# A change to a kernel

A Trainium2 kernel in raw Bass. Each change is traced through the code before it is run; then its result is given, and at the end why.

## The inputs

From the reference program:

~~~python
kernel_name = 'mk_conv_preact_d1_conv_nhwc768_9e1717'
_drawn_inputs = setup_inputs
def setup_inputs(seed: int = 0):
    np.random.seed(seed)
    _w = jnp.asarray
    def _rec_inputs():
        import jax
        import jax.numpy as jnp
        _gk = jax.random.key(seed)
        x = -0.0001538 + 1 * jax.random.normal(jax.random.fold_in(_gk, 1), (8, 32, 32, 768), jnp.float32)
        return x
    x = _rec_inputs()
    def _L0_conv_setup():
        import jax, jax.numpy as jnp
        import numpy as np
        B, Hs, Ws, DIM = (8, 32, 32, 768)
        NH, HD = (12, 64)
        def get_rel_pos(size, rel_pos):
            coords = jnp.arange(size)[:, None] - jnp.arange(size)[None, :] + (size - 1)
            return rel_pos[coords]
        key = jax.random.key(seed)
        ks = jax.random.split(key, 7)
        inv = 1.0 / np.sqrt(DIM)
        return {'x': jax.random.normal(ks[0], (B, Hs, Ws, DIM), jnp.float32), 'qkv_w': jax.random.normal(ks[1], (3 * DIM, DIM), jnp.float32) * inv, 'qkv_b': jax.random.normal(ks[2], (3 * DIM,), jnp.float32) * 0.02, 'proj_w': jax.random.normal(ks[3], (DIM, DIM), jnp.float32) * inv, 'proj_b': jax.random.normal(ks[4], (DIM,), jnp.float32) * 0.02, 'rel_pos_h': jax.random.normal(ks[5], (2 * Hs - 1, HD), jnp.float32) * 0.02, 'rel_pos_w': jax.random.normal(ks[6], (2 * Ws - 1, HD), jnp.float32) * 0.02}
    _L0_conv_all = _L0_conv_setup()
    _L0_conv_in = {k: v for k, v in _L0_conv_all.items() if k in ('qkv_w', 'qkv_b', 'proj_w', 'proj_b', 'rel_pos_h', 'rel_pos_w', )}
    del _L0_conv_all
    return {
        "x": x,
        "L0_conv_qkv_w": _L0_conv_in["qkv_w"],
        "L0_conv_qkv_b": _L0_conv_in["qkv_b"],
        "L0_conv_proj_w": _L0_conv_in["proj_w"],
        "L0_conv_proj_b": _L0_conv_in["proj_b"],
        "L0_conv_rel_pos_h": _L0_conv_in["rel_pos_h"],
        "L0_conv_rel_pos_w": _L0_conv_in["rel_pos_w"],
    }
def setup_inputs(seed=0):
    import zlib
    import numpy as np
    out = dict(_drawn_inputs(seed))
    spreads = {}
    factors = {'L0_conv_qkv_b': 2.739,
     'L0_conv_proj_b': 2.841,
     'L0_conv_rel_pos_h': 3.294,
     'L0_conv_rel_pos_w': 2.838}
    for name, (base, spread) in spreads.items():
        noise = np.random.default_rng([zlib.crc32(name.encode()), seed]).standard_normal(out[name].shape)
        drawn = base * np.exp(spread * noise) if base else spread * noise
        out[name] = jnp.asarray(drawn.astype(out[name].dtype))
    for name, factor in factors.items():
        out[name] = (out[name] * factor).astype(out[name].dtype)
    return out
~~~

## The kernel

This version passes the check below. Parts that the changes do not touch are left out, as marked.

~~~python
from contextlib import ExitStack
import numpy as np
import concourse.bass as bass
from concourse import mybir
F32 = mybir.dt.float32
F32R = mybir.dt.float32r
ACT = mybir.ActivationFunctionType
ALU = mybir.AluOpType
AX_X = mybir.AxisListType.X
P = 128
B, HS, WS, C = 8, 32, 32, 768
T = HS * WS
HALF = T // 2
NH, D = 12, 64
NPAIR = NH // 2
NIT = B * NPAIR
CB = C // P
KB = T // P
NREL = 2 * HS - 1
GROUP = C // 32
PER_GROUP = GROUP // CB
EPS = 1e-5
SCALE = float(D) ** -0.5
def positive(value):
    return not isinstance(value, int) or value > 0
def words(ap):
    return ap.bitcast(F32)
def project_qkv(nc, x_t, w_t, bias_cols, group_mean, qk_hi, qk_lo, v_rows):
    QK = 2 * CB
    VN = C // 2
    VG = 2 * (HALF // P)
    NG = QK + VG
    BANKS, SLOTS = 5, 4
    with ExitStack() as ctx:
        sb = lambda name, shape, dt: ctx.enter_context(nc.sbuf_tensor(name, shape, dt))
        sem = lambda name: ctx.enter_context(nc.semaphore(name))
        w_hi = sb("w_hi", [P, CB, 3 * C], F32R)
        w_lo = sb("w_lo", [P, CB, 3 * C], F32R)
        x_hi = sb("x_hi", [P, 2, CB, HALF], F32R)
        x_lo = sb("x_lo", [P, 2, CB, HALF], F32R)
        x_raw = sb("x_raw", [P, CB, T], F32)
        out_slots = sb("out_slots", [P, SLOTS * (2 * HALF + VN)], F32)
        out_hi, out_lo = (out_slots[:, i * SLOTS * HALF:(i + 1) * SLOTS * HALF].rearrange("p (s t) -> p s t", s=SLOTS) for i in range(2))
        out_v = out_slots[:, 2 * SLOTS * HALF:].rearrange("p (s t) -> p s t", s=SLOTS)
        W_PART = 2 * C
        w_stage = [out_slots[:, i * W_PART:(i + 1) * W_PART].rearrange("p (k n) -> p k n", k=2) for i in range(3)]
        bias = sb("bias", [P, QK], F32)
        mean4 = sb("mean4", [P, P], F32)
        stats = sb("stats", [P, 2 * CB, 6], F32)
        moments = sb("moments", [P, 2], F32)
        gmean = sb("gmean", [P, 2], F32)
        shift = sb("shift", [P, 2], F32)
        spread = sb("spread", [P, 2], F32)
        gvar = sb("gvar", [P, 2], F32)
        std = sb("std", [P, 2], F32)
        rstd = sb("rstd", [P, 2], F32)
        ps = ctx.enter_context(nc.psum_tensor("ps_qkv", [P, BANKS, HALF], F32))
        ps_stat = ctx.enter_context(nc.psum_tensor("ps_stat", [P, HALF], F32))
        consts_in = sem("p1_consts_in")
        w_in = [sem(f"w_in{i}") for i in range(3)]
        w_hi_done = sem("w_hi_done")
        w_lo_done = [sem(f"w_lo_done{i}") for i in range(3)]
        x0_in = [sem(f"x0_in{i}") for i in range(2)]
        x_in = sem("x_in")
        dve_step = sem("dve_step")
        part_mean, gmean_ps, part_var, gvar_ps = sem("part_mean"), sem("gmean_ps"), sem("part_var"), sem("gvar_ps")
        var_ready, std_ready = sem("var_ready"), sem("std_ready")
        x_normed, x_hi_done, x_lo_done = sem("x_normed"), sem("x_hi_done"), sem("x_lo_done")
        group_done = sem("group_done")
        hi_out, lo_out = sem("hi_out"), sem("lo_out")
        v_out = sem("v_out")
        qk_stored = [sem(f"qk_stored{i}") for i in range(SLOTS)]
        v_stored = [sem(f"v_stored{i}") for i in range(SLOTS)]
        block = ctx.enter_context(nc.Block())
        W_PARTS = 3 * CB // 2
        def w_part(tensor, c):
            return tensor[:, 2 * (c // 3):2 * (c // 3) + 2, (c % 3) * C:(c % 3 + 1) * C]
        def w_on_pool(c):
            return c in (2, 5, 6)
        @block.sync
        def _(sp):
            sp.dma_start(bias[:, :], bias_cols).then_inc(consts_in, 16)
            sp.dma_start(mean4[:, :], group_mean).then_inc(consts_in, 16)
            x0 = x_t[0].rearrange("(p k) t -> p k t", k=CB)
            for c in range(2):
                ks = slice(c * CB // 2, (c + 1) * CB // 2)
                sp.dma_start(x_raw[:, ks, :], x0[:, ks, :]).then_inc(x0_in[c], 16)
            w_rows = w_t.rearrange("(p k) n -> p k n", k=CB)
            for c in range(W_PARTS):
                if c >= 3:
                    sp.wait_ge(w_lo_done[c % 3], c // 3)
                sp.dma_start(w_stage[c % 3], w_part(w_rows, c)).then_inc(w_in[c % 3], 16)
            def image(i, last):
                for h in range(2):
                    n = 2 * i + h
                    for g in range(QK):
                        sp.wait_ge(lo_out, n * QK + g + 1)
                        rows = slice((g % CB) * P, (g % CB + 1) * P)
                        cols = slice(h * HALF, (h + 1) * HALF)
                        s = g % SLOTS
                        sp.dma_start(qk_hi[g // CB][i, rows, cols], out_hi[:, s, :]).then_inc(qk_stored[s], 16)
                        sp.dma_start(qk_lo[g // CB][i, rows, cols], out_lo[:, s, :]).then_inc(qk_stored[s], 16)
                        if h == 0 and g == 1 and not last:
                            sp.wait_ge(x_lo_done, 2 * i + 2)
                            sp.dma_start(x_raw[:, :, :], x_t[i + 1].rearrange("(p k) t -> p k t", k=CB)).then_inc(x_in, 16)
                    for g in range(VG):
                        sp.wait_ge(v_out, VG + n * VG + g + 1)
                        kb, c = h * (HALF // P) + g // 2, g % 2
                        dst = v_rows[i, c * (NPAIR // 2):(c + 1) * (NPAIR // 2), :, kb, :].rearrange("j p d -> p j d")
                        sp.dma_start(dst, out_v[:, g % SLOTS, :].rearrange("p (j d) -> p j d", d=P)).then_inc(v_stored[g % SLOTS], 16)
            image(0, False)
            with sp.Fori(1, B - 1) as i:
                image(i, False)
            image(B - 1, True)
            for s in range(SLOTS):
                sp.wait_ge(qk_stored[s], 32 * 2 * B * QK // SLOTS)
                sp.wait_ge(v_stored[s], 16 * 2 * B * VG // SLOTS)
        @block.scalar
        def _(act):
            act.sem_inc(v_out, VG)
            def deviation(i):
                act.wait_ge(var_ready, i + 1)
                nc.scalar.activation(std[:, :], gvar[:, :], ACT.Sqrt).then_inc(std_ready, 1)
            def split_hi(n, h):
                act.wait_ge(x_normed, n + 1)
                nc.scalar.activation(x_hi[:, h], x_raw[:, :, h * HALF:(h + 1) * HALF], ACT.Identity).then_inc(x_hi_done, 1)
            def image(i, last):
                split_hi(2 * i + 1, 1)
                for h in range(2):
                    n = 2 * i + h
                    if h == 1 and not last:
                        split_hi(2 * i + 2, 0)
                    for g in range(QK):
                        s = g % SLOTS
                        if positive(32 * (n * (QK // SLOTS) + g // SLOTS)):
                            act.wait_ge(qk_stored[s], 32 * (n * (QK // SLOTS) + g // SLOTS))
                        act.wait_ge(group_done, n * NG + g + 1)
                        nc.scalar.activation(out_hi[:, s, :].bitcast(F32R), ps[:, g % BANKS, :], ACT.Identity,
                                             bias=bias[:, g:g + 1]).then_inc(hi_out, 1)
                    for g in range(VG):
                        if g == 5 and h == 0 and not last:
                            deviation(i + 1)
                        if positive(16 * (n * (VG // SLOTS) + g // SLOTS)):
                            act.wait_ge(v_stored[g % SLOTS], 16 * (n * (VG // SLOTS) + g // SLOTS))
                        act.wait_ge(group_done, n * NG + QK + g + 1)
                        nc.scalar.activation(out_v[:, g % SLOTS, :], ps[:, (QK + g) % BANKS, 0:VN],
                                             ACT.Identity).then_inc(v_out, 1)
            for c in range(W_PARTS):
                act.wait_ge(w_in[c % 3], 16 * (c // 3 + 1))
                nc.scalar.activation(w_part(w_hi, c), w_stage[c % 3], ACT.Identity,
                                     scale=SCALE if c % 3 == 1 else 1.0).then_inc(w_hi_done, 1)
                if c == 4:
                    deviation(0)
                if c == 5:
                    split_hi(0, 0)
            image(0, False)
            with act.Fori(1, B - 1) as i:
                image(i, False)
            image(B - 1, True)
        @block.gpsimd
        def _(pool):
            for c in filter(w_on_pool, range(W_PARTS)):
                pool.wait_ge(w_hi_done, c + 1)
                nc.gpsimd.tensor_tensor(w_part(w_lo, c), w_stage[c % 3], words(w_part(w_hi, c)),
                                        ALU.subtract).then_inc(w_lo_done[c % 3], 1)
        @block.vector
        def _(dve):
            dve.wait_ge(consts_in, 32)
            nc.vector.tensor_scalar(bias[:, CB:QK], bias[:, CB:QK], SCALE, None, ALU.mult).then_inc(dve_step, 1)
            def split_w_lo(parts):
                for c in parts:
                    dve.wait_ge(w_hi_done, c + 1)
                    nc.vector.scalar_tensor_tensor(w_part(w_lo, c), w_stage[c % 3], SCALE if c % 3 == 1 else 1.0,
                                                   words(w_part(w_hi, c)), ALU.mult, ALU.subtract).then_inc(w_lo_done[c % 3], 1)
            STEPS = 2 * CB + 6
            def statistics(i):
                base = 1 + i * STEPS
                first = isinstance(i, int) and i == 0
                if not first:
                    dve.wait_ge(x_in, 16 * i)
                for j in range(2 * CB):
                    if first and j % CB == 0:
                        dve.wait_ge(x0_in[j // CB], 16)
                    nc.vector.bn_stats(stats[:, j, :], x_raw[:, j // 2, (j % 2) * HALF:(j % 2 + 1) * HALF]).then_inc(dve_step, 1)
                dve.wait_ge(dve_step, base + 2 * CB)
                nc.vector.memset(spread[:, :], 0.0)
                nc.vector.bn_aggr(moments[:, :], stats[:, :, :].rearrange("p a b -> p (a b)")).then_inc(part_mean, 1)
            def group_variance(i):
                base = 1 + i * STEPS + 2 * CB
                dve.wait_ge(gmean_ps, i + 1)
                nc.vector.tensor_copy(gmean[:, :], ps_stat[:, 0:2]).then_inc(dve_step, 1)
                dve.wait_ge(dve_step, base + 1)
                nc.vector.tensor_tensor(shift[:, :], moments[:, :], gmean[:, :], ALU.subtract).then_inc(dve_step, 1)
                dve.wait_ge(dve_step, base + 2)
                nc.vector.tensor_tensor(spread[:, :], shift[:, :], shift[:, :], ALU.mult).then_inc(dve_step, 1)
                dve.wait_ge(dve_step, base + 3)
                nc.vector.tensor_tensor(spread[:, 1:2], spread[:, 0:1], moments[:, 1:2], ALU.add).then_inc(part_var, 1)
            def reciprocal_deviation(i):
                base = 1 + i * STEPS + 2 * CB + 3
                dve.wait_ge(gvar_ps, i + 1)
                nc.vector.tensor_scalar(gvar[:, :], ps_stat[:, 0:2], EPS, None, ALU.add).then_inc(var_ready, 1)
                dve.wait_ge(std_ready, i + 1)
                nc.vector.reciprocal(rstd[:, :], std[:, :]).then_inc(dve_step, 3)
            def normalise(n, h, i):
                dve.wait_ge(dve_step, 1 + (i + 1) * STEPS)
                if positive((n - 1) * NG):
                    dve.wait_ge(group_done, (n - 1) * NG)
                xh = x_raw[:, :, h * HALF:(h + 1) * HALF]
                nc.vector.tensor_scalar(xh, xh, gmean[:, 0:1], rstd[:, 1:2], ALU.subtract, ALU.mult).then_inc(x_normed, 1)
                dve.wait_ge(x_hi_done, n + 1)
                nc.vector.tensor_tensor(x_lo[:, h], xh, words(x_hi[:, h]), ALU.subtract).then_inc(x_lo_done, 1)
            def image(i, last):
                normalise(2 * i + 1, 1, i)
                for h in range(2):
                    n = 2 * i + h
                    if h == 1 and not last:
                        normalise(2 * i + 2, 0, i + 1)
                    for g in range(QK):
                        s = g % SLOTS
                        if h == 0 and g == 6 and not last:
                            statistics(i + 1)
                        if h == 0 and g == 11 and not last:
                            group_variance(i + 1)
                        dve.wait_ge(hi_out, n * QK + g + 1)
                        nc.vector.scalar_tensor_tensor(out_lo[:, s, :].bitcast(F32R), ps[:, g % BANKS, :], bias[:, g:g + 1],
                                                       out_hi[:, s, :], ALU.add, ALU.subtract).then_inc(lo_out, 1)
                    if h == 0 and not last:
                        reciprocal_deviation(i + 1)
            statistics(0)
            split_w_lo((0, 1))
            group_variance(0)
            split_w_lo((3,))
            reciprocal_deviation(0)
            split_w_lo((4,))
            normalise(0, 0, 0)
            split_w_lo((7, 8))
            image(0, False)
            with dve.Fori(1, B - 1) as i:
                image(i, False)
            image(B - 1, True)
        @block.tensor
        def _(pe):
            def group_average(done, ready, col, i):
                pe.wait_ge(ready, i + 1)
                nc.tensor.matmul(ps_stat[:, 0:2], mean4[:, :], col, start=True, stop=True).then_inc(done, 1)
            def image(i, last):
                for h in range(2):
                    n = 2 * i + h
                    pe.wait_ge(x_lo_done, n + 1)
                    for g in range(NG):
                        if BANKS <= g < BANKS + QK:
                            pe.wait_ge(lo_out, n * QK + g - BANKS + 1)
                        else:
                            before = g - BANKS - QK if g >= BANKS else g - BANKS
                            pe.wait_ge(v_out, VG + n * VG + before + 1)
                        if g < QK:
                            out = ps[:, g % BANKS, :]
                            cols = slice(g * P, (g + 1) * P)
                            for k in range(CB):
                                a = [(w_hi, x_hi), (w_hi, x_lo), (w_lo, x_hi)]
                                for j, (w, x) in enumerate(a):
                                    last_mm = nc.tensor.matmul(out, w[:, k, cols], x[:, h, k, :],
                                                               start=(k == 0 and j == 0), stop=(k == CB - 1 and j == 2))
                        else:
                            t, c = (g - QK) // 2, (g - QK) % 2
                            out = ps[:, g % BANKS, 0:VN]
                            toks = slice(t * P, (t + 1) * P)
                            cols = slice(2 * C + c * VN, 2 * C + (c + 1) * VN)
                            for k in range(CB):
                                a = [(x_hi, w_hi), (x_hi, w_lo), (x_lo, w_hi)]
                                for j, (x, w) in enumerate(a):
                                    last_mm = nc.tensor.matmul(out, x[:, h, k, toks], w[:, k, cols],
                                                               start=(k == 0 and j == 0), stop=(k == CB - 1 and j == 2))
                        last_mm.then_inc(group_done, 1)
                        if h == 0 and not last and g == QK - 2:
                            group_average(gmean_ps, part_mean, moments[:, :], i + 1)
                        if h == 0 and not last and g == QK + 2:
                            group_average(gvar_ps, part_var, spread[:, 0:2], i + 1)
            pe.wait_ge(consts_in, 32)
            group_average(gmean_ps, part_mean, moments[:, :], 0)
            group_average(gvar_ps, part_var, spread[:, 0:2], 0)
            for i in range(3):
                pe.wait_ge(w_lo_done[i], 3)
            image(0, False)
            with pe.Fori(1, B - 1) as i:
                image(i, False)
            image(B - 1, True)
def attend(nc, qk_hi, qk_lo, v_pairs, rel_tables, one_hots, identity, rel_scratch, den_scratch, rec_scratch, o_pairs,
           proj_w_t, wp_hi, wp_lo):
    q_hi_d, k_hi_d = qk_hi
    q_lo_d, k_lo_d = qk_lo
    SLOTS = 4
    with ExitStack() as ctx:
        sb = lambda name, shape, dt: ctx.enter_context(nc.sbuf_tensor(name, shape, dt))
        pb = lambda name, shape: ctx.enter_context(nc.psum_tensor(name, shape, F32))
        sem = lambda name: ctx.enter_context(nc.semaphore(name))
        two = lambda name, shape, dt: [sb(f"{name}{i}", shape, dt) for i in range(2)]
        q_hi = two("q_hi", [P, 2, T], F32R)
        q_lo = two("q_lo", [P, 2, T], F32R)
        q_max = two("q_max", [P, 2, T], F32R)
        k_hi = two("k_hi", [P, 2, T], F32R)
# ... lines 302 to 307 left out
        rel = sb("rel", [P, T], F32)
        prob = sb("prob", [P, 2, SLOTS, T], F32)
        prob_sum = sb("prob_sum", [P, 2, T], F32)
        raw = sb("raw", [P, T], F32)
# ... lines 312 to 325 left out
        h_rows = [slice(D, D + HS), slice(0, HS)]
        w_rows = [slice(D + HS, P), slice(HS, D)]
        max_row = [slice(D, D + 1), slice(0, 1)]
        ones_rows = sem("ones_rows")
# ... lines 330 to 347 left out
        SCORES = 2 * KB
        TILES = 2 * 2 * KB
        TILE_AT = ((), (), (4, 5, 6, 7)) + 3 * ((0, 2, 3, 5, 6, 7),) + ((0, 2, 4, 6, 7), (0, 2, 4, 5, 6))
        PER_STEP = [len(at) for at in TILE_AT]
        FIRST_TILE = [sum(PER_STEP[:kb]) for kb in range(KB)]
        MEMSETS = 7
        CONSTS_OUT = 5
        def pairs(engine, pair):
            for n in range(3):
                pair(n, n % 2)
            with engine.Fori(1, NIT // 2 - 2) as j:
                pair(2 * j + 1, 1)
                pair(2 * j + 2, 0)
            for n in range(NIT - 3, NIT):
                pair(n, n % 2)
        def rel_rows(n, s, e, axis):
            if axis == 0:
                return rel[h_rows[e], :], q_hi[s][h_rows[e], e, :], q_lo[s][h_rows[e], e, :]
            high, low = (x[s][w_rows[e], e, :].rearrange("p (h w) -> p h w", w=WS) for x in (q_hi, q_lo))
            return rel[w_rows[e], :].rearrange("p (w h) -> p h w", h=HS), high, low
        def rel_low(engine, n, s, e, axis):
            raw_rows, high, low = rel_rows(n, s, e, axis)
            engine.wait_ge(rel_hi_done[e], 2 * n + axis + 1)
            engine.tensor_tensor(low, raw_rows, words(high), ALU.subtract).then_inc(rel_lo_done[e], 1)
        def before(n, end):
            return not isinstance(n, int) or n < end
        @block.sync
        def _(sp):
            def load_qp(n):
                for part, src in enumerate((q_hi_d, q_lo_d)):
                    sp.dma_start(words(qp[own[part], :, :]), src[n].rearrange("(e p) t -> p e t", e=2)).then_inc(qp_in, 16)
            load_qp(0)
            sp.wait_ge(memsets, 1)
# ... lines 381 to 386 left out
            def load_high(n, s):
                for e in range(2):
                    for dst, src in ((q_hi, q_hi_d), (k_hi, k_hi_d)):
                        sp.dma_start(words(dst[s][own[e], e, :]), src[n][own[e], :]).then_inc(hi_in, 16)
            def load_low(n, s):
                for dst, src in ((q_lo, q_lo_d), (k_lo, k_lo_d)):
                    for e in range(2):
                        sp.dma_start(words(dst[s][own[e], e, :]), src[n][own[e], :]).then_inc(lo_v_in, 16)
            def load_v(n, s):
                sp.dma_start(v[s][:, :, :], v_pairs[n]).then_inc(lo_v_in, 16)
            def store_offs(n, s):
                for e in range(2):
                    sp.wait_ge(offs_out, 8 * n + 4 * (e + 1))
                    sp.dma_start(rel_scratch[s, e], offs[:, e, :]).then_inc(offs_stored, 16)
            def load_rel(n, s):
                sp.wait_ge(offs_stored, 32 * (n + 1))
                for a, rows in enumerate((h_rows, w_rows)):
                    for e in range(2):
                        src = bass.AP(rel_scratch.tensor, ((2 * s + e) * P + a * D) * T, [[T, HS], [T + WS, HS], [1, WS]])
                        sp.dma_start(rel[rows[e], :].rearrange("p (a b) -> p a b", b=WS), src).then_inc(rel_in, 16)
            def load_max_rows(n, s):
                sp.wait_ge(max_t_done, n + 1)
                for e in range(2):
                    dst = words(q_max[s][max_row[e], e, :]).rearrange("p (a b) -> p a b", b=P)
                    sp.dma_start(dst, words(mx_t[e * KB:(e + 1) * KB, :])).then_inc(max_rows_in, 16)
            def reshape_denominators(n):
                sp.wait_ge(den_out, n + 1)
# ... lines 414 to 421 left out
                for e in range(2):
                    src = bass.AP(rec_scratch.tensor, e * T, [[0, D], [1, T]])
                    sp.dma_start(rec[own[e], :], src).then_inc(rec_in, 16)
            def store_o(n):
                sp.wait_ge(o_done, n + 1)
                sp.dma_start(o_pairs[n], o[:, :]).then_inc(o_stored, 16)
# ... lines 428 to 441 left out
            def pair(n, s):
# ... lines 443 to 457 left out
                if before(n, NIT - 2):
                    for e in range(2):
                        sp.wait_ge(rel_lo_done[e], 2 * (n + 2))
                if isinstance(n, int):
                    k = wp_part[n]
                    if k > 0:
# ... lines 464 to 475 left out
            sp.wait_ge(o_stored, 16 * NIT)
        @block.gpsimd
        def _(pool):
            def low_rows(n, s, axis):
                rel_low(pool, n, s, 1, axis)
                pool.wait_ge(rel_lo_done[1], 2 * n + axis + 1)
            nc.gpsimd.memset(offs[:, 0, 0:P], 0.0).then_inc(memsets, 1)
            nc.gpsimd.memset(ones[:, :], 1.0).then_inc(memsets, 1)
            for s in range(2):
                nc.gpsimd.memset(words(k_lo[s][:, :, :]), 0.0).then_inc(memsets, 1)
                nc.gpsimd.memset(words(q_max[s][:, :, :]), 0.0).then_inc(memsets, 1)
            nc.gpsimd.memset(mx[:, :], 0.0).then_inc(memsets, 1)
            pool.wait_ge(memsets, MEMSETS)
            low_rows(0, 0, 0)
            low_rows(0, 0, 1)
            def pair(n, s):
                for kb in range(1, KB):
                    if kb in (3, 4) and before(n, NIT - 1):
                        pool.wait_ge(sums[0], (KB - 1) * n + kb - 1)
                        low_rows(n + 1, 1 - s, kb - 3)
                    pool.wait_ge(exp_done, SCORES * n + 2 * kb + 1)
                    if kb == 1:
                        if positive(n):
                            pool.wait_ge(den_done, n)
                        nc.gpsimd.tensor_tensor(prob_sum[:, 0, :], prob[:, 0, 0, :], prob[:, 0, 1, :], ALU.add).then_inc(sums[0], 1)
                    else:
                        pool.wait_ge(sums[0], (KB - 1) * n + kb - 1)
                        nc.gpsimd.tensor_tensor(prob_sum[:, 0, :], prob_sum[:, 0, :], prob[:, 0, kb % SLOTS, :],
                                                ALU.add).then_inc(sums[0], 1)
            pairs(pool, pair)
        @block.scalar
        def _(act):
            act.wait_ge(consts_in, 16 * 7)
            nc.scalar.activation(table_hi[:, :], offs[:, 0, 0:P], ACT.Identity).then_inc(consts_out, 1)
            for s in range(2):
                for e in range(2):
                    nc.scalar.activation(k_hi[s][own[1 - e], e, :], rel[own[1 - e], :], ACT.Identity).then_inc(consts_out, 1)
            act.wait_ge(tables_done, 1)
            def copy_offs(n, chunks=range(4)):
                for c in chunks:
                    e, half = c // 2, c % 2
                    act.wait_ge(offs_done, 4 * n + c + 1)
                    if half == 0 and positive(n):
                        act.wait_ge(offs_stored, 32 * n)
                    cols = slice(half * HALF, (half + 1) * HALF)
                    nc.scalar.activation(offs[own[0], e, cols], aux[own[0], cols], ACT.Identity).then_inc(offs_out, 1)
                    nc.scalar.activation(offs[own[1], e, :].rearrange("p (w h) -> p h w", h=HS)[:, half * HS // 2:(half + 1) * HS // 2, :],
                                         aux[own[1], cols].rearrange("p (h w) -> p h w", w=WS), ACT.Identity).then_inc(offs_out, 1)
            def rel_high(n, s):
                act.wait_ge(rel_in, 64 * (n + 1))
                for axis in range(2):
                    raw_rows, high, _ = rel_rows(n, s, 1, axis)
                    nc.scalar.activation(high, raw_rows, ACT.Identity).then_inc(rel_hi_done[1], 1)
            def copy_q(n, s):
                act.wait_ge(hi_in, 16 * 4 * (n + 1))
                for e in range(2):
                    nc.scalar.activation(q_max[s][own[e], e, :], words(q_hi[s][own[e], e, :]), ACT.Identity).then_inc(q_copied, 1)
            def copy_output(n):
                act.wait_ge(pv_done, KB * (n + 1))
                if positive(n):
                    act.wait_ge(o_done, n)
                nc.scalar.activation(raw[:, :], ps_o[:, :], ACT.Identity).then_inc(raw_out, 1)
            def copy_denominators(n):
                act.wait_ge(den_done, n + 1)
                if positive(n):
                    act.wait_ge(den_stored, 16 * n)
                nc.scalar.activation(den[:, :], aux[:, :], ACT.Identity).then_inc(den_out, 1)
            copy_offs(0)
            copy_offs(1)
            rel_high(0, 0)
            copy_q(0, 0)
            def exp(n, kb, e):
                act.wait_ge(s_done, SCORES * n + 2 * kb + e + 1)
                if positive(KB * n + kb - SLOTS + 1):
                    act.wait_ge(pv_done, KB * n + kb - SLOTS + 1)
                    summed = max(kb - SLOTS, 1) if kb >= SLOTS else kb - SLOTS + 1
                    act.wait_ge(sums[e], (KB - 1) * n + summed)
                nc.scalar.activation(prob[:, e, kb % SLOTS, :], ps_s[:, e, :], ACT.Exp).then_inc(exp_done, 1)
            def pair(n, s):
                for kb in range(KB):
# ... lines 556 to 567 left out
                    if kb == 3 and before(n, NIT - 1):
                        copy_q(n + 1, 1 - s)
                    if kb == 5 and isinstance(n, int):
                        k = wp_part[n]
                        act.wait_ge(wp_in, 16 * (k + 1))
                        nc.scalar.activation(wp_hi[:, k, :], wp_raw[:, :], ACT.Identity).then_inc(wp_hi_done, 1)
            pairs(act, pair)
            copy_output(NIT - 1)
            copy_denominators(NIT - 1)
        @block.vector
        def _(dve):
            dve.wait_ge(consts_out, 1)
            nc.vector.tensor_tensor(table_lo[:, :], offs[:, 0, 0:P], words(table_hi[:, :]), ALU.subtract).then_inc(tables_done, 1)
            dve.wait_ge(memsets, MEMSETS)
            for s in range(2):
                for e in range(2):
                    nc.vector.memset(words(k_lo[s][max_row[e], e, :]), 1.0).then_inc(ones_rows, 1)
            def split_rel(n, s):
                dve.wait_ge(rel_in, 64 * (n + 1))
                if positive(SCORES * (n - 1)):
                    dve.wait_ge(s_done, SCORES * (n - 1))
                for axis in range(2):
                    raw_rows, high, _ = rel_rows(n, s, 0, axis)
                    nc.vector.tensor_copy(high, raw_rows).then_inc(rel_hi_done[0], 1)
                for axis in range(2):
                    rel_low(dve, n, s, 0, axis)
            def row_max(n, t):
                dve.wait_ge(tile_done, TILES * n + t + 1)
                if t == 0 and positive(n):
                    dve.wait_ge(max_ready, n)
                nc.vector.reduce_max(half_max[:, t:t + 1], aux[:, (t % 2) * HALF:(t % 2 + 1) * HALF], AX_X).then_inc(max_done, 1)
            def negate_max(n):
                dve.wait_ge(max_done, TILES * (n + 1))
                if positive(n):
                    dve.wait_ge(max_t_ps, n)
                nc.vector.reduce_max(mx[:, 0:2 * KB], half_max[:, :].rearrange("p (t h) -> p t h", h=2), AX_X).then_inc(max_ready, 1)
                dve.wait_ge(max_t_ps, n + 1)
                if positive(n):
                    dve.wait_ge(max_rows_in, 32 * n)
                nc.vector.tensor_scalar(mx_t[:, :], aux[0:2 * KB, 0:P], -1.0, None, ALU.mult).then_inc(max_t_done, 1)
            def add(n, kb):
                dve.wait_ge(exp_done, SCORES * n + 2 * kb + 2)
                if kb == 1:
                    if positive(n):
                        dve.wait_ge(den_done, n)
                    nc.vector.tensor_tensor(prob_sum[:, 1, :], prob[:, 1, 0, :], prob[:, 1, 1, :], ALU.add).then_inc(sums[1], 1)
                else:
                    dve.wait_ge(sums[1], (KB - 1) * n + kb - 1)
                    nc.vector.tensor_tensor(prob_sum[:, 1, :], prob_sum[:, 1, :], prob[:, 1, kb % SLOTS, :],
                                            ALU.add).then_inc(sums[1], 1)
            def invert_denominators(n):
                dve.wait_ge(den_in, 16 * (n + 1))
                if positive(n):
                    dve.wait_ge(rec_stored, 16 * n)
                nc.vector.reciprocal(rec_cols[:, :], den_cols[:, :]).then_inc(rec_small, 1)
            def normalise(n):
                dve.wait_ge(rec_in, 32 * (n + 1))
                dve.wait_ge(raw_out, n + 1)
                if positive(n):
                    dve.wait_ge(o_stored, 16 * n)
                nc.vector.tensor_tensor(o[:, :], raw[:, :], rec[:, :], ALU.mult).then_inc(o_done, 1)
            split_rel(0, 0)
            for u in range(2 * KB):
# ... lines 631 to 634 left out
            def pair(n, s):
# ... lines 636 to 642 left out
                for kb in range(1, KB):
                    tiles = range(FIRST_TILE[kb], FIRST_TILE[kb] + PER_STEP[kb]) if before(n, NIT - 1) else ()
                    for t in tiles[:-1]:
                        row_max(n + 1, t)
# ... lines 647 to 650 left out
                    if kb == 4 and positive(n):
                        invert_denominators(n - 1)
                    if kb == 6 and isinstance(n, int):
                        k = wp_part[n]
                        dve.wait_ge(wp_hi_done, k + 1)
                        nc.vector.tensor_tensor(wp_lo[:, k, :], wp_raw[:, :], words(wp_hi[:, k, :]),
                                                ALU.subtract).then_inc(wp_lo_done, 1)
                if before(n, NIT - 1):
                    negate_max(n + 1)
# ... lines 660 to 664 left out
            normalise(NIT - 1)
        @block.tensor
        def _(pe):
            def offsets(n, chunks=range(4)):
                pe.wait_ge(qp_in, 32 * (n + 1))
                for c in chunks:
                    e, half = c // 2, c % 2
                    cols = slice(half * HALF, (half + 1) * HALF)
                    if c < 2:
                        if positive(n - 1):
                            pe.wait_ge(max_t_done, n - 1)
                        elif isinstance(n, int) and n == 1:
                            pe.wait_ge(offs_out, 8)
                    else:
                        pe.wait_ge(offs_out, 8 * n + 2 * (c - 1))
                    nc.tensor.matmul(aux[:, cols], table_hi[:, :], qp[:, e, cols], start=True, stop=False)
                    nc.tensor.matmul(aux[:, cols], table_lo[:, :], qp[:, e, cols], start=False, stop=True).then_inc(offs_done, 1)
            def max_tile(n, s, t):
                e, qb, half = t // (2 * KB), t // 2 % KB, t % 2
# ... lines 684 to 691 left out
                if t % (2 * KB) == 0:
                    pe.wait_ge(rel_hi_done[e], 2 * (n + 1))
                mm = nc.tensor.matmul(aux[:, half * HALF:(half + 1) * HALF], q_hi[s][:, e, qb * P:(qb + 1) * P],
                                      k_hi[s][:, e, half * HALF:(half + 1) * HALF], start=True, stop=True)
                mm.then_inc(tile_done, 1)
            def transpose_max(n):
                pe.wait_ge(max_ready, n + 1)
                nc.tensor.transpose(aux[:, 0:P], mx[:, :], ident[:, :]).then_inc(max_t_ps, 1)
            def scores(n, s, e, kb, j):
                keys = slice(kb * P, (kb + 1) * P)
# ... lines 702 to 712 left out
                for half in range(2):
                    cols = slice(half * HALF, (half + 1) * HALF)
                    mm = nc.tensor.matmul(ps_s[:, e, cols], k[s][:, e, keys], q[s][:, e, cols],
                                          start=(j == 0), stop=(j == 2))
                if j == 2:
                    mm.then_inc(s_done, 1)
            def values(n, s, kb):
                pe.wait_ge(exp_done, SCORES * n + 2 * kb + 2)
                for half in range(2):
                    for e in range(2):
                        cols = slice(half * HALF, (half + 1) * HALF)
                        mm = nc.tensor.matmul(ps_o[own[e], cols], v[s][:, kb, own[e]], prob[:, e, kb % SLOTS, cols],
                                              start=(kb == 0), stop=(kb == KB - 1))
                mm.then_inc(pv_done, 1)
            def denominators(n):
                if before(n, NIT - 3):
                    pe.wait_ge(offs_out, 8 * (n + 4))
                if before(n, NIT - 1):
                    pe.wait_ge(max_t_done, n + 2)
                for e in range(2):
                    pe.wait_ge(sums[e], (KB - 1) * (n + 1))
                for half in range(2):
                    for e in range(2):
                        cols = slice(half * HALF, (half + 1) * HALF)
                        mm = nc.tensor.matmul(aux[own[e], cols], ones[:, :], prob_sum[:, e, cols], start=True, stop=True)
                mm.then_inc(den_done, 1)
            pe.wait_ge(tables_done, 1)
# ... lines 740 to 772 left out
                def tile(place):
                    nonlocal t
                    if place in TILE_AT[kb] and before(n, NIT - 1):
                        max_tile(n + 1, 1 - s, t)
                        t += 1
# ... lines 778 to 791 left out
            def pair(n, s):
                first_step(n, s)
                for kb in range(1, KB):
                    step(n, s, kb)
# ... lines 796 to 798 left out
def project_out(nc, x_t, o_pairs, w_hi, w_lo, v_bias_cols, bias_cols, out_t):
    with ExitStack() as ctx:
        sb = lambda name, shape, dt: ctx.enter_context(nc.sbuf_tensor(name, shape, dt))
        sem = lambda name: ctx.enter_context(nc.semaphore(name))
# ... lines 803 to 809 left out
        ps = ctx.enter_context(nc.psum_tensor("ps_y", [P, CB, HALF], F32))
# ... lines 811 to 818 left out
        def _(sp):
            sp.dma_start(v_bias[:, :], v_bias_cols).then_inc(bias_in, 16)
            sp.dma_start(bias[:, :], bias_cols).then_inc(bias_in, 16)
            def load_o(i, h):
                cols = slice(h * HALF, (h + 1) * HALF)
                sp.dma_start(o_raw[:, h], o_pairs[i].rearrange("j p t -> p j t")[:, :, cols]).then_inc(o_in[h], 16)
            def load_x(i, h):
                cols = slice(h * HALF, (h + 1) * HALF)
                sp.dma_start(x_res[:, h], x_t[i].rearrange("(k p) t -> p k t", p=P)[:, :, cols]).then_inc(x_in[h], 16)
            for load in (load_o, load_x):
                for h in range(2):
                    load(0, h)
            def image(i, last):
                for h in range(2):
                    n = 2 * i + h
                    for g in range(CB):
                        sp.wait_ge(y_done, n * CB + g + 1)
                        sp.dma_start(out_t[i, g * P:(g + 1) * P, h * HALF:(h + 1) * HALF], y[:, g, :]).then_inc(y_stored[g], 16)
                    if not last:
                        sp.wait_ge(o_lo_done, n + 1)
                        load_o(i + 1, h)
                        load_x(i + 1, h)
            image(0, False)
            with sp.Fori(1, B - 1) as i:
                image(i, False)
            image(B - 1, True)
            for g in range(CB):
                sp.wait_ge(y_stored[g], 16 * 2 * B)
        @block.scalar
        def _(act):
            act.wait_ge(bias_in, 32)
            def split_hi(i, h, n):
                act.wait_ge(o_in[h], 16 * (i + 1))
                if not (isinstance(n, int) and n < 2):
                    act.wait_ge(block_done, (n - 1) * CB)
                for k in range(CB):
                    nc.scalar.activation(o_hi[:, h, k, :], o_raw[:, h, k, :], ACT.Identity,
                                         bias=v_bias[:, k:k + 1]).then_inc(o_hi_done, 1)
            split_hi(0, 0, 0)
            split_hi(0, 1, 1)
            with act.Fori(0, B - 1) as i:
                for h in range(2):
                    split_hi(i + 1, h, 2 * i + 2 + h)
        @block.vector
        def _(dve):
            dve.wait_ge(bias_in, 32)
            def split_lo(n, h):
                for k in range(CB):
                    dve.wait_ge(o_hi_done, n * CB + k + 1)
                    op = nc.vector.scalar_tensor_tensor(o_lo[:, h, k, :], o_raw[:, h, k, :], v_bias[:, k:k + 1],
                                                        words(o_hi[:, h, k, :]), ALU.add, ALU.subtract)
                op.then_inc(o_lo_done, 1)
            def finish(i, n, h):
                for g in range(CB):
                    dve.wait_ge(block_done, n * CB + g + 1)
                    if g == 0:
                        dve.wait_ge(x_in[h], 16 * (i + 1))
                    if positive(16 * n):
                        dve.wait_ge(y_stored[g], 16 * n)
                    nc.vector.scalar_tensor_tensor(y[:, g, :], ps[:, g, :], bias[:, g:g + 1], x_res[:, h, g, :],
                                                   ALU.add, ALU.add).then_inc(y_done, 1)
            split_lo(0, 0)
            split_lo(1, 1)
            def image(i):
                for h in range(2):
                    finish(i, 2 * i + h, h)
                    split_lo(2 * i + h + 2, h)
            image(0)
            with dve.Fori(1, B - 1) as i:
                image(i)
            for h in range(2):
                finish(B - 1, 2 * (B - 1) + h, h)
        @block.tensor
        def _(pe):
            def image(i, first):
                for h in range(2):
                    n = 2 * i + h
                    pe.wait_ge(o_lo_done, n + 1)
                    for g in range(CB):
                        if not (first and h == 0):
                            pe.wait_ge(y_done, (n - 1) * CB + g + 1)
                        cols = slice(g * P, (g + 1) * P)
                        for k in range(CB):
                            for j, (w, o) in enumerate(((w_hi, o_hi), (w_hi, o_lo), (w_lo, o_hi))):
                                mm = nc.tensor.matmul(ps[:, g, :], w[:, k, cols], o[:, h, k, :],
                                                      start=(k == 0 and j == 0), stop=(k == CB - 1 and j == 2))
                        mm.then_inc(block_done, 1)
            image(0, True)
            with pe.Fori(1, B) as i:
                image(i, False)
def build(nc, io):
    scratch = lambda name, shape: nc.dram_tensor(name, shape, F32, kind="Internal").ap()
# ... lines 911 to 920 left out
    with ExitStack() as ctx:
        wp_hi, wp_lo = (ctx.enter_context(nc.sbuf_tensor(name, [P, CB, C], F32R)) for name in ("wp_hi", "wp_lo"))
# ... lines 923 to 926 left out
def shape_constants():
    q = np.arange(P) // PER_GROUP
    token = np.arange(T)
    j = np.arange(HS)[:, None]
    return {
        "group_mean": (q[:, None] == q[None, :]).astype(np.float32) / PER_GROUP,
        "one_hots": np.concatenate([HS - 1 - j == token // WS, WS - 1 - j == token % WS]).astype(np.float32),
        "identity": np.eye(P, dtype=np.float32),
    }
def kernel(x, L0_conv_qkv_w, L0_conv_qkv_b, L0_conv_proj_w, L0_conv_proj_b, L0_conv_rel_pos_h, L0_conv_rel_pos_w):
# ... lines 937 to 952 left out
    io = {n: nc.dram_tensor(n, a.shape, F32, kind="ExternalInput").ap() for n, a in arrays.items()}
    io["out_t"] = nc.dram_tensor("out_t", (B, C, T), F32, kind="ExternalOutput").ap()
# ... lines 955 to 959 left out
~~~

## The check

Each version is built for the chip and then run in the instruction-level simulator with its race detector on. The run must end, and the outputs must be finite and agree with the reference within bounds. A version can fail by a data race, a semaphore race, a deadlock, NaN or inf, wrong values, a read of memory that it has not written, or a refusal by the build. The simulator fills memory that was never written with NaN and refuses most reads of bytes that still belong to an earlier tile.

## Change 1, to the kernel above

~~~diff
--- before.py
+++ after.py
@@ -43,7 +43,8 @@
         out_hi, out_lo = (out_slots[:, i * SLOTS * HALF:(i + 1) * SLOTS * HALF].rearrange("p (s t) -> p s t", s=SLOTS) for i in range(2))
         out_v = out_slots[:, 2 * SLOTS * HALF:].rearrange("p (s t) -> p s t", s=SLOTS)
         W_PART = 2 * C
-        w_stage = [out_slots[:, i * W_PART:(i + 1) * W_PART].rearrange("p (k n) -> p k n", k=2) for i in range(3)]
+        stages = [out_slots[:, at:at + W_PART].rearrange("p (k n) -> p k n", k=2)
+                  for at in (0, W_PART, SLOTS * (2 * HALF + VN) - W_PART)]
         bias = sb("bias", [P, QK], F32)
         mean4 = sb("mean4", [P, P], F32)
         stats = sb("stats", [P, 2 * CB, 6], F32)
@@ -59,7 +60,7 @@
         consts_in = sem("p1_consts_in")
         w_in = [sem(f"w_in{i}") for i in range(3)]
         w_hi_done = sem("w_hi_done")
-        w_lo_done = [sem(f"w_lo_done{i}") for i in range(3)]
+        q_lo_done, kv_lo_done = sem("q_lo_done"), sem("kv_lo_done")
         x0_in = [sem(f"x0_in{i}") for i in range(2)]
         x_in = sem("x_in")
         dve_step = sem("dve_step")
@@ -72,11 +73,12 @@
         qk_stored = [sem(f"qk_stored{i}") for i in range(SLOTS)]
         v_stored = [sem(f"v_stored{i}") for i in range(SLOTS)]
         block = ctx.enter_context(nc.Block())
-        W_PARTS = 3 * CB // 2
         def w_part(tensor, c):
-            return tensor[:, 2 * (c // 3):2 * (c // 3) + 2, (c % 3) * C:(c % 3 + 1) * C]
-        def w_on_pool(c):
-            return c in (2, 5, 6)
+            k, n = c % 3, c // 3
+            return tensor[:, 2 * k:2 * k + 2, n * C:(n + 1) * C]
+        def w_stage(c):
+            return stages[min(c, 2)]
+        SPLIT_BEFORE = {0: 3, 2: 4, 4: 5, 6: 6, 8: 7, 10: 8}
         @block.sync
         def _(sp):
             sp.dma_start(bias[:, :], bias_cols).then_inc(consts_in, 16)
@@ -86,10 +88,14 @@
                 ks = slice(c * CB // 2, (c + 1) * CB // 2)
                 sp.dma_start(x_raw[:, ks, :], x0[:, ks, :]).then_inc(x0_in[c], 16)
             w_rows = w_t.rearrange("(p k) n -> p k n", k=CB)
-            for c in range(W_PARTS):
-                if c >= 3:
-                    sp.wait_ge(w_lo_done[c % 3], c // 3)
-                sp.dma_start(w_stage[c % 3], w_part(w_rows, c)).then_inc(w_in[c % 3], 16)
+            def load_w(c):
+                if c == 3:
+                    sp.wait_ge(q_lo_done, 3)
+                elif c > 3:
+                    sp.wait_ge(kv_lo_done, c - 3)
+                sp.dma_start(w_stage(c), w_part(w_rows, c)).then_inc(w_in[min(c, 2)], 16)
+            for c in range(4):
+                load_w(c)
             def image(i, last):
                 for h in range(2):
                     n = 2 * i + h
@@ -100,6 +106,8 @@
                         s = g % SLOTS
                         sp.dma_start(qk_hi[g // CB][i, rows, cols], out_hi[:, s, :]).then_inc(qk_stored[s], 16)
                         sp.dma_start(qk_lo[g // CB][i, rows, cols], out_lo[:, s, :]).then_inc(qk_stored[s], 16)
+                        if isinstance(n, int) and n == 0 and g + 1 in SPLIT_BEFORE:
+                            load_w(SPLIT_BEFORE[g + 1])
                         if h == 0 and g == 1 and not last:
                             sp.wait_ge(x_lo_done, 2 * i + 2)
                             sp.dma_start(x_raw[:, :, :], x_t[i + 1].rearrange("(p k) t -> p k t", k=CB)).then_inc(x_in, 16)
@@ -118,6 +126,10 @@
         @block.scalar
         def _(act):
             act.sem_inc(v_out, VG)
+            def split_w_hi(c):
+                act.wait_ge(w_in[min(c, 2)], 16 * (max(c - 2, 0) + 1))
+                nc.scalar.activation(w_part(w_hi, c), w_stage(c), ACT.Identity,
+                                     scale=SCALE if c // 3 == 1 else 1.0).then_inc(w_hi_done, 1)
             def deviation(i):
                 act.wait_ge(var_ready, i + 1)
                 nc.scalar.activation(std[:, :], gvar[:, :], ACT.Sqrt).then_inc(std_ready, 1)
@@ -131,6 +143,8 @@
                     if h == 1 and not last:
                         split_hi(2 * i + 2, 0)
                     for g in range(QK):
+                        if isinstance(n, int) and n == 0 and g in SPLIT_BEFORE:
+                            split_w_hi(SPLIT_BEFORE[g])
                         s = g % SLOTS
                         if positive(32 * (n * (QK // SLOTS) + g // SLOTS)):
                             act.wait_ge(qk_stored[s], 32 * (n * (QK // SLOTS) + g // SLOTS))
@@ -145,33 +159,28 @@
                         act.wait_ge(group_done, n * NG + QK + g + 1)
                         nc.scalar.activation(out_v[:, g % SLOTS, :], ps[:, (QK + g) % BANKS, 0:VN],
                                              ACT.Identity).then_inc(v_out, 1)
-            for c in range(W_PARTS):
-                act.wait_ge(w_in[c % 3], 16 * (c // 3 + 1))
-                nc.scalar.activation(w_part(w_hi, c), w_stage[c % 3], ACT.Identity,
-                                     scale=SCALE if c % 3 == 1 else 1.0).then_inc(w_hi_done, 1)
-                if c == 4:
-                    deviation(0)
-                if c == 5:
-                    split_hi(0, 0)
+            split_w_hi(0)
+            split_w_hi(1)
+            deviation(0)
+            split_w_hi(2)
+            split_hi(0, 0)
             image(0, False)
             with act.Fori(1, B - 1) as i:
                 image(i, False)
             image(B - 1, True)
         @block.gpsimd
         def _(pool):
-            for c in filter(w_on_pool, range(W_PARTS)):
+            for c in range(3):
                 pool.wait_ge(w_hi_done, c + 1)
-                nc.gpsimd.tensor_tensor(w_part(w_lo, c), w_stage[c % 3], words(w_part(w_hi, c)),
-                                        ALU.subtract).then_inc(w_lo_done[c % 3], 1)
+                nc.gpsimd.tensor_tensor(w_part(w_lo, c), w_stage(c), words(w_part(w_hi, c)), ALU.subtract).then_inc(q_lo_done, 1)
         @block.vector
         def _(dve):
             dve.wait_ge(consts_in, 32)
             nc.vector.tensor_scalar(bias[:, CB:QK], bias[:, CB:QK], SCALE, None, ALU.mult).then_inc(dve_step, 1)
-            def split_w_lo(parts):
-                for c in parts:
-                    dve.wait_ge(w_hi_done, c + 1)
-                    nc.vector.scalar_tensor_tensor(w_part(w_lo, c), w_stage[c % 3], SCALE if c % 3 == 1 else 1.0,
-                                                   words(w_part(w_hi, c)), ALU.mult, ALU.subtract).then_inc(w_lo_done[c % 3], 1)
+            def split_w_lo(c):
+                dve.wait_ge(w_hi_done, c + 1)
+                nc.vector.scalar_tensor_tensor(w_part(w_lo, c), w_stage(c), SCALE if c // 3 == 1 else 1.0,
+                                               words(w_part(w_hi, c)), ALU.mult, ALU.subtract).then_inc(kv_lo_done, 1)
             STEPS = 2 * CB + 6
             def statistics(i):
                 base = 1 + i * STEPS
@@ -217,6 +226,8 @@
                         normalise(2 * i + 2, 0, i + 1)
                     for g in range(QK):
                         s = g % SLOTS
+                        if isinstance(n, int) and n == 0 and g - 1 in SPLIT_BEFORE:
+                            split_w_lo(SPLIT_BEFORE[g - 1])
                         if h == 0 and g == 6 and not last:
                             statistics(i + 1)
                         if h == 0 and g == 11 and not last:
@@ -227,13 +238,9 @@
                     if h == 0 and not last:
                         reciprocal_deviation(i + 1)
             statistics(0)
-            split_w_lo((0, 1))
             group_variance(0)
-            split_w_lo((3,))
             reciprocal_deviation(0)
-            split_w_lo((4,))
             normalise(0, 0, 0)
-            split_w_lo((7, 8))
             image(0, False)
             with dve.Fori(1, B - 1) as i:
                 image(i, False)
@@ -248,6 +255,8 @@
                     n = 2 * i + h
                     pe.wait_ge(x_lo_done, n + 1)
                     for g in range(NG):
+                        if isinstance(n, int) and n == 0 and g in (QK // 2, QK):
+                            pe.wait_ge(kv_lo_done, 3 if g < QK else 6)
                         if BANKS <= g < BANKS + QK:
                             pe.wait_ge(lo_out, n * QK + g - BANKS + 1)
                         else:
@@ -279,8 +288,7 @@
             pe.wait_ge(consts_in, 32)
             group_average(gmean_ps, part_mean, moments[:, :], 0)
             group_average(gvar_ps, part_var, spread[:, 0:2], 0)
-            for i in range(3):
-                pe.wait_ge(w_lo_done[i], 3)
+            pe.wait_ge(q_lo_done, 3)
             image(0, False)
             with pe.Fori(1, B - 1) as i:
                 image(i, False)
~~~

### Trace

1. The diff, hunk by hunk.
 - `stages`: three views of `out_slots`, the third moved to the tail; `w_stage` becomes a function.
 - Semaphores: `w_lo_done[0..2]` becomes `q_lo_done` and `kv_lo_done`.
 - `w_part`: c now runs over k pairs within q, then k, then v. `SPLIT_BEFORE` is new.
 - SP: `load_w(0..3)` up front, `load_w(4..8)` inside image 0, h=0.
 - ACT: `split_w_hi(0..2)` up front, 3..8 at g=0,2,..,10.
 - Pool: c=0..2. DVE: c=3..8 at g=1,3,..,11, with the old calls removed from the prologue.
 - PE: `q_lo_done` 3 before image 0; `kv_lo_done` 3 at g=6 and 6 at g=12.

2. Stage addresses. HALF=512, VN=384, SLOTS=4, so `out_slots` has 4*(1024+384)=5632 words. `out_hi` is 0..2048, `out_lo` is 2048..4096 and `out_v` is 4096..5632. W_PART is 1536, so the stages are 0..1536, 1536..3072 and 4096..5632. Stage 2 is exactly `out_v` and touches neither `out_hi` nor `out_lo`. No access leaves the tensor, and total space does not change.

3. Coverage of the weights. `k, n = c % 3, c // 3` gives c=0,1,2 as q for k pairs 0,1,2; 3..5 as k; 6..8 as v. All nine rectangles are named once. The scale moves from `c % 3 == 1` to `c // 3 == 1`, again the k columns. Pool has no scale in its `ALU.subtract`, and its c=0..2 all have scale 1. DVE multiplies by the same SCALE as ACT. Pool's operands are all SBUF. The values match the old split.

4. Can a stage be reloaded while it is read? `load_w(3)` waits `q_lo_done` 3: all three Pool subtractions have finished, and Pool's c=2 waited `w_hi_done` 3, so ACT's read of stage 2 has finished too. For c=4, `sp.wait_ge(kv_lo_done, c - 3)` is 1: DVE finished c=3, having waited `w_hi_done` 4. For c=8 the wait is 5, which is c=7 on DVE after `w_hi_done` 8. Both readers precede each overwrite.

5. Can different DMAs meet one wait on `w_in[2]`? The Trainium skill's DMA page warns that two in-flight DMAs sharing a semaphore can satisfy a count early. Here c=2 expects 16, c=3 expects 32 and c=8 expects 112. By step 4 each next load is issued only after ACT consumed the previous one, so one DMA at most is in flight on `w_in[2]`. `kv_lo_done` is incremented only by DVE and `q_lo_done` only by Pool; the latter is waited only at its full value.

6. Prologue progress. ACT does c=0, c=1, then `deviation(0)` waits `var_ready`. DVE itself no longer waits on `w_hi_done` there: `statistics(0)`, `group_variance(0)` and `reciprocal_deviation(0)` need x0, ACT's `std_ready` and the two PE averages, which PE issues before `pe.wait_ge(q_lo_done, 3)`. ACT then gives `std_ready`, c=2, and `split_hi(0, 0)` against `normalise(0, 0, 0)`. No circle.

7. Do the removed `split_w_lo` calls leave DVE neighbours unordered? They supplied waits on `w_hi_done` only, not on DVE completion. `moments` reaches `shift` through part_mean, PE and `gmean_ps`. The `spread` memset precedes `bn_aggr`, whose completion is in that chain; VectorE is strict FIFO, as the Trainium skill's TensorE page says. `shift` and `spread` retain waits base+2 and base+3. `rstd` is read after `dve_step` reaches 1+18=19: 1 for bias, 12 stats, 3, then 3. Between `normalise(0,0,0)` and `normalise(1,1,0)` the x halves differ. Nothing depended on the removed work.

8. First trip in image 0, h=0. ACT and DVE pass the second half's `split_hi` and `normalise`. ACT g=0 waits for load 3, which SP issued up front; `w_hi_done` becomes 4. It evacuates groups 0 and 1. DVE does lo 0; at g=1 it splits c=3 (`kv_lo_done`=1), then lo 1. SP at g=1 has `lo_out` 2, loads c=4 with its wait met, then waits `x_lo_done` 2, already due, and loads x. ACT at g=2 receives c=4.

9. Middle trip. ACT g=3 gives `hi_out` 4; DVE at g=3 had split c=4, so lo 3 follows. SP g=3 loads c=5 (`kv_lo_done` 2). ACT g=4 splits 5, and DVE g=5 splits it before its `hi_out` 6 wait, giving `kv_lo_done` 3. PE at g=6 needs that 3, and none of its producers needs group 6: groups 0..5 require at most `lo_out` 1. Does `statistics(1)` at DVE g=6 block? It needs `x_in` 16, issued by SP at g=1. It opens.

10. Last trips. SP g=5 loads 6, g=7 loads 7, g=9 loads 8 after `lo_out` 10 and `kv_lo_done` 5. DVE g=9 split c=7 before lo 9, so both hold. ACT g=10 splits 8. DVE g=11 splits 8 (`kv_lo_done` 6), then `group_variance(1)` waits `gmean_ps` 2, produced by PE after group 10; group 10 needs only `lo_out` 6 and part_mean 2 from g=6. PE g=12 needs 6 and `lo_out` 8. Store waits such as `qk_stored[0]` 32 at ACT g=4 follow SP's g=0 store. No deadlock.

11. Are weights read before they are written? Groups 0..5 use columns 0..768, complete at `q_lo_done` 3, with `w_hi` covered through Pool's waits. Groups 6..11 need parts 3..5, covered by `kv_lo_done` 3. V groups need parts 6..8, covered by 6. While PE reads q columns, ACT and DVE write k or v columns: disjoint bytes, though the two-row rectangles interleave. The earlier kernel also read one column third while another of the same rows was being written, so such interleaving already existed; here the actual words do not meet.

12. Do output writes hit a live stage? Pool may still read stage 1, which covers `out_hi` slot 3 and `out_lo` slots 0 and 1. ACT's first `out_hi` write waits `group_done` 1, and PE's first group follows `q_lo_done` 3. DVE's `out_lo` follows `hi_out`. ACT's first `out_v` write waits `group_done` 13, which follows `kv_lo_done` 6 at PE g=12; c=8 has then been read by ACT and DVE. All closed.

13. Later images. `isinstance(n, int) and n == 0` is false for loop values, for n=1 and for n=14, so no new split is issued twice. `split_w_lo` does not touch `dve_step`, so `STEPS` bases hold. Old names `W_PARTS`, `w_on_pool` and `w_lo_done` have no remaining printed user. The omitted lines lie in the attention phase, the output projection and the build code, outside the changed function.

14. Weighing. No fault survives. The riskiest new access is `out_v` over stage 2 still in use during group evacuation, and it is closed by `pe.wait_ge(kv_lo_done, 3 if g < QK else 6)` ahead of `group_done` 13. The remaining doubt is the interleaved rectangles of step 11. The forecast is a pass.

Verdict before the run: it passes the check (chance of passing: 91 in 100).

### Result

The version passed the check.

## Why change 1 passed

A near version deadlocked:

~~~text
DeadlockException: Deadlock detected!
simulate(): machine quiescent with 17 timeline(s) still parked — deadlock:
  core 0 I-1192: parked on SemWait { wait: SyncWait { sync_type: semaphore, id: 121, ant_name: Some("hi_out"), wait_mode: sem_ge_imm, wait_value: Some(5), wait_reg: None }, receive_overhead_ns: 7 }
  core 0 I-1628: parked on SemWait { wait: SyncWait { sync_type: semaphore, id: 106, ant_name: Some("kv_lo_done"), wait_mode: sem_ge_imm, wait_value: Some(3), wait_reg: None }, receive_overhead_ns: 12 }
[cut]
~~~

From that version to this one:

~~~diff
--- before.py
+++ after.py
@@ -74,5 +74,4 @@
         v_stored = [sem(f"v_stored{i}") for i in range(SLOTS)]
         block = ctx.enter_context(nc.Block())
-        W_PARTS = 3 * CB // 2
         def w_part(tensor, c):
             k, n = c % 3, c // 3
@@ -90,5 +89,5 @@
                 sp.dma_start(x_raw[:, ks, :], x0[:, ks, :]).then_inc(x0_in[c], 16)
             w_rows = w_t.rearrange("(p k) n -> p k n", k=CB)
-            for c in range(W_PARTS):
+            def load_w(c):
                 if c == 3:
                     sp.wait_ge(q_lo_done, 3)
@@ -96,4 +95,6 @@
                     sp.wait_ge(kv_lo_done, c - 3)
                 sp.dma_start(w_stage(c), w_part(w_rows, c)).then_inc(w_in[min(c, 2)], 16)
+            for c in range(4):
+                load_w(c)
             def image(i, last):
                 for h in range(2):
@@ -106,4 +107,6 @@
                         sp.dma_start(qk_hi[g // CB][i, rows, cols], out_hi[:, s, :]).then_inc(qk_stored[s], 16)
                         sp.dma_start(qk_lo[g // CB][i, rows, cols], out_lo[:, s, :]).then_inc(qk_stored[s], 16)
+                        if isinstance(n, int) and n == 0 and g + 1 in SPLIT_BEFORE:
+                            load_w(SPLIT_BEFORE[g + 1])
                         if h == 0 and g == 1 and not last:
                             sp.wait_ge(x_lo_done, 2 * i + 2)
~~~

The easiest break was SP's place in the loop of image 0. ACT at g=4 waits `qk_stored[0]` 32, which only SP's two stores of group 0 supply. Now `for c in range(4)` leaves only loads 0 to 3 ahead of those stores, and `if isinstance(n, int) and n == 0 and g + 1 in SPLIT_BEFORE:` puts load 6 after the stores of group 5. DVE gives `kv_lo_done` 3 at g=5, before its lo 5, so SP's wait for load 6 is met.

The near version ran `for c in range(W_PARTS)` on SP, all nine loads before any store. Loads 4 and 5 go out, since DVE gives counts 1 and 2 at g=1 and g=3. Load 6 needs 3. That count follows DVE's g=4, which waits `hi_out` 5; ACT cannot give it without `qk_stored[0]` 32; SP's store stands behind load 6. The message shows `hi_out` 5, DVE's wait, in I-1192, and `kv_lo_done` 3 in I-1628. The latter is SP's load 6 or PE's wait at g=6, which has the same value; the message names no engine. The deciding rule comes from the code: SP executes its waits in program order.

The trace in hindsight. The forecast was right. Step 10 decided it, with "Store waits such as `qk_stored[0]` 32 at ACT g=4 follow SP's g=0 store", supported by steps 8 and 9, which place loads 4 and 5 after the stores of groups 1 and 3. The recounts agree: `w_in[2]` 32 for c=3 and 112 for c=8, `dve_step` 19, `group_done` 13, `lo_out` 6 and 8, stage 1 over `out_hi` slot 3 and `out_lo` slots 0 and 1. Step 11's remaining doubt, the interleaved rectangles of weight columns, is settled for the simulator by the pass; a chip is not run. No step rested on left-out lines.

To carry over. When loads that wait on a consumer are moved into a loop whose queue also issues the stores that free output slots, follow that queue in order: no load may stand ahead of a store that is needed before the count on which that load waits can be reached.
